# A change to a kernel

A Trainium2 kernel in Tile for eight cores. Each change is traced through the code before it is run; then its result is given, and at the end why.

## The reference

~~~python
import numpy as np
import jax
import jax.numpy as jnp
def _softmax(x, axis=-1):
    return jax.nn.softmax(x, axis=axis)
def _gelu(x):
    return jax.nn.gelu(x, approximate=True)
def _silu(x):
    return jax.nn.silu(x)
def _sigmoid(x):
    return jax.nn.sigmoid(x)
def _layernorm(x, axis=-1, eps=1e-05):
    m = jnp.mean(x, axis=axis, keepdims=True)
    v = jnp.var(x, axis=axis, keepdims=True)
    return (x - m) / jnp.sqrt(v + eps)
def _scatter_add(tgt, idx, src, axis=0):
    return tgt.at[idx].add(src)
def _segment_sum(src, seg, n):
    return jax.ops.segment_sum(src, seg, n)
kernel_name = 'mk_macaron_d1_jaxref_r4_230e6f'
def setup_float32(seed: int=0):
    np.random.seed(seed)
    _w = jnp.asarray
    def _L0_attn_setup():
        import jax, jax.numpy as jnp
        import numpy as np
        B, S, D, H = (2, 256, 256, 16)
        DK = D // H
        DE = D // 8
        SCALE = 1.0 / float(np.sqrt(DK))
        def _reference_tuple_inner(X, Wq, Wk, Wv, Wo, We):
            b, s, d = X.shape
            h, dk = (H, d // H)
            ctx = X @ We.T
            influence = jnp.einsum('bqe,bke->bqk', ctx, ctx)
            def heads(W):
                return (X @ W.T).reshape(b, s, h, dk).transpose(0, 2, 1, 3)
            Q, K, V = (heads(Wq), heads(Wk), heads(Wv))
            scores = jnp.einsum('bhqd,bhkd->bhqk', Q, K) * SCALE + 0.1 * influence[:, None]
            attn = jax.nn.softmax(scores, axis=-1)
            out = jnp.einsum('bhqk,bhkd->bhqd', attn, V)
            out = out.transpose(0, 2, 1, 3).reshape(b, s, d) @ Wo.T
            return (out, attn)
        key = jax.random.key(0)
        ks = jax.random.split(key, 6)
        p = lambda k, shape: jax.random.normal(k, shape, dtype=jnp.float32) * 0.02
        return {'X': jax.random.normal(ks[0], (B, S, D), dtype=jnp.float32), 'Wq': p(ks[1], (D, D)), 'Wk': p(ks[2], (D, D)), 'Wv': p(ks[3], (D, D)), 'Wo': p(ks[4], (D, D)), 'We': p(ks[5], (DE, D))}
    _L0_attn_in = _L0_attn_setup()
    def _L0_ffn_setup():
        import jax, jax.numpy as jnp
        import numpy as np
        BLOCK = 16
        _GRID = jnp.array([0.0, 0.5, 1.0, 1.5, 2.0, 3.0, 4.0, 6.0], dtype=jnp.float32)
        _MID = jnp.array([0.25, 0.75, 1.25, 1.75, 2.5, 3.5, 5.0], dtype=jnp.float32)
        def fp4_quant_dequant(x):
            shape = x.shape
            xb = x.reshape(shape[:-1] + (shape[-1] // BLOCK, BLOCK))
            scale = jnp.max(jnp.abs(xb), axis=-1, keepdims=True) / 6.0
            scale = jnp.maximum(scale, jnp.float32(1e-12))
            xn = xb / scale
            idx = jnp.searchsorted(_MID, jnp.abs(xn))
            q = _GRID[idx] * jnp.sign(xn) * scale
            return q.reshape(shape)
        def fp4_linear(x, w):
            xq = fp4_quant_dequant(x)
            wq = fp4_quant_dequant(w)
            return jnp.einsum('bsk,nk->bsn', xq, wq)
        key = jax.random.key(0)
        k1, k2, k3, k4 = jax.random.split(key, 4)
        H, I = (256, 704)
        x = jax.random.normal(k1, (4, 1024, H), dtype=jnp.float32)
        w_gate = jax.random.normal(k2, (I, H), dtype=jnp.float32) * 0.02
        w_up = jax.random.normal(k3, (I, H), dtype=jnp.float32) * 0.02
        w_down = jax.random.normal(k4, (H, I), dtype=jnp.float32) * 0.02
        return {'x': x, 'w_gate': w_gate, 'w_up': w_up, 'w_down': w_down}
    _L0_ffn_in = _L0_ffn_setup()
    _d = {'L0_attn_X': _L0_attn_in['X'], 'L0_attn_Wq': _L0_attn_in['Wq'], 'L0_attn_Wk': _L0_attn_in['Wk'], 'L0_attn_Wv': _L0_attn_in['Wv'], 'L0_attn_Wo': _L0_attn_in['Wo'], 'L0_attn_We': _L0_attn_in['We'], 'L0_ffn_w_gate': _L0_ffn_in['w_gate'], 'L0_ffn_w_up': _L0_ffn_in['w_up'], 'L0_ffn_w_down': _L0_ffn_in['w_down']}
    _x0 = _d['L0_attn_X']
    _d['L0_attn_X'] = jax.random.normal(jax.random.fold_in(jax.random.key(0), 1), (1, 4096, 256), dtype=_x0.dtype)
    del _x0
    return _d
def reference_float32(L0_attn_X, L0_attn_Wq, L0_attn_Wk, L0_attn_Wv, L0_attn_Wo, L0_attn_We, L0_ffn_w_gate, L0_ffn_w_up, L0_ffn_w_down):
    def _L0_attn_ref(X, Wq, Wk, Wv, Wo, We):
        import jax, jax.numpy as jnp
        import numpy as np
        B, S, D, H = (2, 256, 256, 16)
        DK = D // H
        DE = D // 8
        SCALE = 1.0 / float(np.sqrt(DK))
        def _reference_tuple_inner(X, Wq, Wk, Wv, Wo, We):
            b, s, d = X.shape
            h, dk = (H, d // H)
            ctx = X @ We.T
            influence = jnp.einsum('bqe,bke->bqk', ctx, ctx)
            def heads(W):
                return (X @ W.T).reshape(b, s, h, dk).transpose(0, 2, 1, 3)
            Q, K, V = (heads(Wq), heads(Wk), heads(Wv))
            scores = jnp.einsum('bhqd,bhkd->bhqk', Q, K) * SCALE + 0.1 * influence[:, None]
            attn = jax.nn.softmax(scores, axis=-1)
            out = jnp.einsum('bhqk,bhkd->bhqd', attn, V)
            out = out.transpose(0, 2, 1, 3).reshape(b, s, d) @ Wo.T
            return (out, attn)
        return _reference_tuple_inner(X, Wq, Wk, Wv, Wo, We)[0]
    def _L0_ffn_ref(x, w_gate, w_up, w_down):
        import jax, jax.numpy as jnp
        import numpy as np
        BLOCK = 16
        _GRID = jnp.array([0.0, 0.5, 1.0, 1.5, 2.0, 3.0, 4.0, 6.0], dtype=jnp.float32)
        _MID = jnp.array([0.25, 0.75, 1.25, 1.75, 2.5, 3.5, 5.0], dtype=jnp.float32)
        def fp4_quant_dequant(x):
            shape = x.shape
            xb = x.reshape(shape[:-1] + (shape[-1] // BLOCK, BLOCK))
            scale = jnp.max(jnp.abs(xb), axis=-1, keepdims=True) / 6.0
            scale = jnp.maximum(scale, jnp.float32(1e-12))
            xn = xb / scale
            idx = jnp.searchsorted(_MID, jnp.abs(xn))
            q = _GRID[idx] * jnp.sign(xn) * scale
            return q.reshape(shape)
        def fp4_linear(x, w):
            xq = fp4_quant_dequant(x)
            wq = fp4_quant_dequant(w)
            return jnp.einsum('bsk,nk->bsn', xq, wq)
        gate = fp4_linear(x, w_gate)
        y = fp4_linear(x, w_up)
        h = jax.nn.silu(gate) * y
        return fp4_linear(h, w_down)
    x = L0_attn_X
    x = x + 0.5 * _L0_ffn_ref(_layernorm(x, axis=-1), L0_ffn_w_gate, L0_ffn_w_up, L0_ffn_w_down)
    x = x + _L0_attn_ref(_layernorm(x, axis=-1), L0_attn_Wq, L0_attn_Wk, L0_attn_Wv, L0_attn_Wo, L0_attn_We)
    x = x + 0.5 * _L0_ffn_ref(_layernorm(x, axis=-1), L0_ffn_w_gate, L0_ffn_w_up, L0_ffn_w_down)
    return x
_drawn_inputs = setup_float32
def setup_float32(seed=0):
    import zlib
    import numpy as np
    out = dict(_drawn_inputs(seed))
    spreads = {}
    factors = {'L0_attn_Wq': 8.0,
     'L0_attn_Wk': 8.0,
     'L0_attn_Wv': 8.0,
     'L0_attn_Wo': 8.0,
     'L0_attn_We': 8.0}
    for name, (base, spread) in spreads.items():
        noise = np.random.default_rng([zlib.crc32(name.encode()), seed]).standard_normal(out[name].shape)
        drawn = base * np.exp(spread * noise) if base else spread * noise
        out[name] = jnp.asarray(drawn.astype(out[name].dtype))
    for name, factor in factors.items():
        out[name] = (out[name] * factor).astype(out[name].dtype)
    return out
def setup_inputs():
    return {k: jnp.asarray(v).astype(jnp.bfloat16) for k, v in setup_float32(0).items()}
def reference(**inputs):
    out = reference_float32(**{k: v.astype(jnp.float32) for k, v in inputs.items()})
    return jax.tree.map(lambda v: v.astype(jnp.bfloat16), out)
~~~

## The kernel

This version passes the check below.

~~~python
import math
import concourse.bass as bass
from concourse import mybir
F32 = mybir.dt.float32
BF = mybir.dt.bfloat16
I32 = mybir.dt.int32
I16 = mybir.dt.int16
OP = mybir.AluOpType
AF = mybir.ActivationFunctionType
AX = mybir.AxisListType
ALL = ("core_a", "core_b", "hbm")
GROUPS = [list(range(8))]
D = 256
INNER = 704
BLK = 16
NT = 4
SHARD = INNER // 8
HALF = INNER // 2
DEPTH = 64
SHIFT_ROW = 48
OCT = 128.0 / math.log(2.0)
SHIFT = 64.0
DVE_EVERY = 6
def input_shard_spec():
    return {
        "L0_attn_X": (None, ALL, None),
        "L0_attn_Wq": (ALL, None),
        "L0_attn_Wk": (ALL, None),
        "L0_attn_Wv": (ALL, None),
        "L0_ffn_w_gate": (ALL, None),
        "L0_ffn_w_up": (ALL, None),
        "L0_ffn_w_down": (ALL, None),
    }
def kernel(tc, ins, outs):
    nc = tc.nc
    x_in = ins["L0_attn_X"]
    out = outs[0]
    from contextlib import ExitStack
    with ExitStack() as ctx:
        const = ctx.enter_context(tc.tile_pool(name="const", bufs=1))
        big = ctx.enter_context(tc.tile_pool(name="big", bufs=1))
        work = ctx.enter_context(tc.tile_pool(name="work", bufs=4))
        small = ctx.enter_context(tc.tile_pool(name="small", bufs=8))
        ppool = ctx.enter_context(tc.tile_pool(name="ppool", bufs=16))
        ps_sc = ctx.enter_context(tc.tile_pool(name="ps_sc", bufs=3, space=bass.MemoryType.PSUM))
        ps_pv = ctx.enter_context(tc.tile_pool(name="ps_pv", bufs=1, space=bass.MemoryType.PSUM))
        ps_mi = ctx.enter_context(tc.tile_pool(name="ps_mi", bufs=1, space=bass.MemoryType.PSUM))
        def bc(ap, n):
            return ap.unsqueeze(2).to_broadcast([ap.shape[0], ap.shape[1], n])
        xraw = const.tile([128, NT, D], BF, name="xraw")
        xv = x_in[0, :, :].rearrange("(t p) d -> p t d", p=128)
        wraw = const.tile([128, 688], BF, name="wraw")
        nc.sync.dma_start(out=wraw[0:SHARD, 0:256], in_=ins["L0_ffn_w_gate"][:, :])
        nc.scalar.dma_start(out=wraw[0:SHARD, 256:512], in_=ins["L0_ffn_w_up"][:, :])
        nc.gpsimd.dma_start(out=xraw[:, 0, :], in_=xv[:, 0, :])
        nc.sync.dma_start(out=xraw[:, 1:NT, :], in_=xv[:, 1:NT, :])
        nc.scalar.dma_start(out=wraw[:, 512:688],
                            in_=ins["L0_ffn_w_down"][:, :].rearrange("n (q i) -> (n q) i", q=4))
        identf = const.tile([128, 128], F32, name="identf")
        nc.gpsimd.memset(identf[:], 1.0)
        nc.gpsimd.affine_select(out=identf[:], in_=identf[:], pattern=[[-1, 128]], base=0,
                                channel_multiplier=1, compare_op=OP.is_equal, fill=0.0)
        ident = const.tile([128, 128], BF, name="ident")
        nc.gpsimd.tensor_copy(ident[:], identf[:])
        nat = {}
        for nm in ("q", "k"):
            nat[nm] = const.tile([128, D], BF, name="nat" + nm)
            nc.gpsimd.memset(nat[nm][:], 0.0)
        for nm in ("q", "k"):
            w = ins["L0_attn_W" + nm]
            for h in range(2):
                nc.sync.dma_start(out=nat[nm][64 * h:64 * h + 16, :], in_=w[16 * h:16 * h + 16, :])
                nc.sync.dma_start(out=nat[nm][64 * h + 16:64 * h + 48, :], in_=ins["L0_attn_We"][:, :])
        natv = const.tile([32, D], BF, name="natv")
        nc.sync.dma_start(out=natv[:], in_=ins["L0_attn_Wv"][:, :])
        nato = const.tile([128, 2, D], BF, name="nato")
        nc.sync.dma_start(out=nato[:], in_=ins["L0_attn_Wo"][:, :].rearrange("(a p) d -> p a d", p=128))
        rowm = const.tile([1, 3, 128], F32, name="rowm")
        nc.gpsimd.memset(rowm[:], 0.0)
        for h in range(2):
            b = 64 * h
            nc.gpsimd.memset(rowm[:, 0, b:b + 16], 0.25 * OCT)
            nc.gpsimd.memset(rowm[:, 0, b + 16:b + 48], 0.1 * OCT)
            nc.gpsimd.memset(rowm[:, 1, b + SHIFT_ROW:b + SHIFT_ROW + 1], -SHIFT * OCT)
            nc.gpsimd.memset(rowm[:, 2, b + SHIFT_ROW:b + SHIFT_ROW + 2], 1.0)
        mhalf = const.tile([128, NT], F32, name="mhalf")
        nc.gpsimd.memset(mhalf[:], -0.5)
        ones = const.tile([128, 1], F32, name="ones")
        nc.gpsimd.memset(ones[:], 1.0)
        one1 = const.tile([1, 1], F32, name="one1")
        nc.gpsimd.memset(one1[:], 1.0)
        clk = {"pe": 0.0, "act": 0.0, "dve": 0.0, "pool": 0.0}
        LAT = {"pe": 0.2, "act": 0.2, "dve": 0.14, "pool": 0.2}
        cur = [None]
        chains = []
        class Chain:
            def __init__(self, g, pri, t=0.0, tol=0.02):
                self.g, self.pri, self.t, self.tol = g, pri, t, tol
                self.ended = False
                self.req = None
                self.resume()
            def resume(self):
                prev, cur[0] = cur[0], self
                try:
                    self.req = next(self.g)
                except StopIteration:
                    self.ended = True
                cur[0] = prev
            def start(self):
                if self.req[0] == "ev":
                    return math.inf
                at = max(self.t, clk[self.req[0]])
                for ring in self.req[2:]:
                    at = max(at, ring.free())
                return at
        in_order = [False]
        def spawn(g, pri, tol=0.02, at=None):
            if in_order[0]:
                for _ in g:
                    pass
                return
            t = at if at is not None else (cur[0].t if cur[0] else 0.0)
            chains.append(Chain(g, pri, t, tol))
        def now():
            return cur[0].t
        def delay(x):
            cur[0].t += x
        class Ring:
            def __init__(self, n):
                self.n, self.out = n, []
            def free(self):
                k = len(self.out) - self.n
                return -1.0 if k < 0 else math.inf if self.out[k] is None else self.out[k]
            def take(self):
                self.out.append(None)
                return len(self.out) - 1
            def give(self, k):
                self.out[k] = now()
            def live(self):
                return sum(x is None for x in self.out[-self.n:])
        sc_ring, pd_ring, p_ring, h_ring = Ring(3), Ring(6), Ring(12), Ring(5)
        class Lock:
            held, t = False, 0.0
        mi = Lock()
        def grab():
            yield ("ev", lambda: None if mi.held else mi.t)
            mi.held = True
        def drop():
            mi.held = False
            mi.t = now()
        marks = {}
        def mark(what):
            marks[what] = now()
        def need(what):
            yield ("ev", lambda: marks.get(what))
        def drive():
            while chains:
                chains.sort(key=lambda c: c.pri)
                for c in list(chains):
                    while not c.ended and c.req[0] == "ev":
                        t = c.req[1]()
                        if t is None:
                            break
                        c.t = max(c.t, t)
                        c.resume()
                chains[:] = [c for c in chains if not c.ended]
                if not chains:
                    return
                st = [(c.start(), c) for c in chains]
                at = min(x for x, _ in st)
                if at == math.inf:
                    raise RuntimeError("every chain waits: " + str([(c.pri, c.req) for c in chains]))
                first = next(c for x, c in st if x <= at + 1e-9)
                for x, c in st:
                    if c.req[0] == first.req[0] and x <= at + (c.tol if c.pri < first.pri - 0.05 else 0.02):
                        at, first = x, c
                        break
                e, cost = first.req[0], first.req[1]
                clk[e] = at + cost
                first.t = at + cost + LAT[e]
                first.resume()
                if first.ended:
                    chains.remove(first)
        attending, heavy = [False], [0]
        def moments(xs, tagp):
            T = len(xs)
            st = small.tile([128, T, 6], F32, name="ln_st" + tagp)
            mv = small.tile([128, T, 2], F32, name="ln_mv" + tagp)
            r = small.tile([128, T], F32, name="ln_r" + tagp)
            for i, xa in enumerate(xs):
                yield ("dve", 0.34)
                nc.vector.bn_stats(out=st[:, i, :], in_=xa)
            yield ("dve", 0.07 * T)
            for i in range(T):
                nc.vector.bn_aggr(out=mv[:, i, :], in_=st[:, i, :])
            yield ("pool", 0.9)
            nc.gpsimd.tensor_scalar(out=r[:], in0=mv[:, :, 1], scalar1=1e-5, scalar2=None, op0=OP.add)
            nc.gpsimd.tensor_tensor(out=r[:], in0=r[:], in1=mhalf[:, 0:T], op=OP.pow)
            return mv, r
        def normalize(xa, oa, mv, r, i):
            yield ("dve", 0.33)
            nc.vector.tensor_scalar(out=oa, in0=xa, scalar1=mv[:, i, 0:1], scalar2=r[:, i:i + 1],
                                    op0=OP.subtract, op1=OP.mult)
        def layernorm(xa, oa, tagp):
            mv, r = yield from moments([xa], tagp)
            yield from normalize(xa, oa, mv, r, 0)
        def quant(src, dst, N, floor, tagp, R=128):
            nb = N // BLK
            us = N / 960.0 + 0.065
            s3 = src.rearrange("p (b k) -> p b k", k=BLK)
            am = small.tile([R, nb], F32, name="q_am" + tagp)
            inv = small.tile([R, nb], F32, name="q_inv" + tagp)
            yield ("dve", us)
            nc.vector.tensor_reduce(out=am[:], in_=s3, axis=AX.X, op=OP.max, apply_absolute_value=True)
            yield ("dve", 0.08)
            nc.vector.tensor_scalar(out=am[:], in0=am[:], scalar1=1.0 / 6.0, scalar2=floor, op0=OP.mult, op1=OP.max)
            yield ("dve", nb * 8 / 960.0)
            nc.vector.reciprocal(inv[:], am[:])
            v = work.tile([R, N], F32, name="q_v" + tagp, bufs={"h": 5, "x": 4}.get(tagp, 1))
            c = work.tile([R, N], BF, name="q_c" + tagp, bufs={"h": 5, "x": 4}.get(tagp, 1))
            v3 = v[:].rearrange("p (b k) -> p b k", k=BLK)
            yield ("dve", us)
            nc.vector.scalar_tensor_tensor(out=v3, in0=s3, scalar=1.0 - 2.0 ** -22, in1=bc(inv[:], BLK),
                                           op0=OP.mult, op1=OP.mult)
            yield ("dve", us / 2 + 0.03)
            nc.vector.tensor_scalar(out=c[:].bitcast(I16), in0=v[:].bitcast(I16).rearrange("p (n w) -> p n w", w=2)[:, :, 1],
                                    scalar1=0x7F80, scalar2=None, op0=OP.bitwise_and)
            yield ("dve", us / 4 + 0.04)
            nc.vector.tensor_scalar(out=c[:], in0=c[:], scalar1=1.0, scalar2=1.5 * 2.0 ** 22, op0=OP.max, op1=OP.mult)
            yield ("dve", us)
            nc.vector.tensor_add(v[:], v[:], c[:])
            yield ("dve", us)
            nc.vector.tensor_sub(v[:], v[:], c[:])
            yield ("dve", us)
            nc.vector.tensor_mul(dst.rearrange("p (b k) -> p b k", k=BLK), v3, bc(am[:], BLK))
        GATHER = 4.2
        def gather(dst, src, pat, kind="repeat"):
            yield ("pool", GATHER)
            with tc.collective(replica_groups=GROUPS, shared_outs=[dst], sems=1) as cc:
                (recv,) = cc.sems
                inc = cc.remote_dma_broadcast_einops(dst, src, remote_sem=recv, **{kind: pat})
                cc.wait_inc(recv, inc, acquire=[dst])
        def evac(dst, src, cost):
            if attending[0]:
                yield ("dve", cost)
                nc.vector.tensor_copy(dst, src)
            else:
                yield ("act", cost)
                nc.scalar.copy(dst, src)
        wall = const.tile([128, 8, 608], BF, name="wall")
        wq = const.tile([128, 688], BF, name="wq")
        wsend = const.tile([128, 608], BF, name="wsend")
        nc.gpsimd.memset(wsend[:, 352:608], 0.0)
        def weights_in():
            yield from quant(wraw[0:SHARD, 0:512], wq[0:SHARD, 0:512], 512, 1e-12, "wi", SHARD)
            yield from grab()
            yield ("pe", 0.5)
            pw = ps_mi.tile([128, 352], BF, name="pw", tag="mi")
            for a in range(4):
                nc.tensor.transpose(pw[:, a * SHARD:(a + 1) * SHARD], wq[0:SHARD, a * 128:(a + 1) * 128],
                                    ident[0:SHARD, 0:SHARD])
            yield from evac(wsend[:, 0:352], pw[:, 0:352], 0.36)
            drop()
            yield from gather(wall[:, :, 0:352], wsend[:, 0:352], "R p f -> S p R f")
            mark("in")
        def weights_down():
            yield from quant(wraw[:, 512:688], wq[:, 512:688], 176, 1e-12, "wd")
            yield from grab()
            yield ("pe", 0.4)
            pw = ps_mi.tile([128, 256], BF, name="pw", tag="mi")
            for a in range(2):
                nc.tensor.transpose(pw[0:SHARD, a * 128:(a + 1) * 128],
                                    wq[:, 512 + a * SHARD:512 + (a + 1) * SHARD], ident[:])
            yield ("act", 0.35)
            for a in range(2):
                nc.scalar.copy(
                    wsend[0:SHARD, 352 + a * 128:352 + (a + 1) * 128].rearrange("p (q n) -> p n q", q=4),
                    pw[0:SHARD, a * 128:(a + 1) * 128].rearrange("p (n q) -> p n q", q=4))
            drop()
            yield from gather(wall[:, :, 352:608], wsend[:, 352:608], "R p f -> S p R f")
            mark("down")
        wT = {}
        wvT = const.tile([128, 2, 32], BF, name="wvT")
        woT = const.tile([128, 2, 256], BF, name="woT")
        qscale = const.tile([128, 1], F32, name="qscale")
        qbias = const.tile([128, 1], F32, name="qbias")
        kbias = const.tile([128, 1], F32, name="kbias")
        def attn_weights():
            yield from grab()
            yield ("pe", 1.2)
            psr = ps_mi.tile([128, 3], F32, name="psr", tag="mi")
            for i in range(3):
                nc.tensor.matmul(psr[:, i:i + 1], lhsT=rowm[:, i, :], rhs=one1[:], start=True, stop=True)
            yield ("act", 0.2)
            for i, dst in enumerate((qscale, qbias, kbias)):
                nc.scalar.copy(dst[:], psr[:, i:i + 1])
            drop()
            for nm in ("q", "k"):
                yield from grab()
                yield ("pe", 0.3)
                p = ps_mi.tile([128, 2, 128], BF, name="pwt", tag="mi")
                for a in range(2):
                    nc.tensor.transpose(p[:, a, :], nat[nm][:, a * 128:(a + 1) * 128], ident[:])
                yield ("act", 0.26)
                wT[nm] = const.tile([128, 2, 128], BF, name="wT" + nm)
                nc.scalar.copy(wT[nm][:], p[:])
                drop()
            yield from grab()
            yield ("pe", 0.3)
            p = ps_mi.tile([128, 2, 32], BF, name="pwt", tag="mi")
            for a in range(2):
                nc.tensor.transpose(p[:, a, :], natv[:, a * 128:(a + 1) * 128], ident[0:32, 0:32])
            yield ("act", 0.12)
            nc.scalar.copy(wvT[:], p[:])
            drop()
            yield from grab()
            yield ("pe", 0.5)
            p = ps_mi.tile([128, 2, 2, 128], BF, name="pwt", tag="mi")
            for a in range(2):
                for b in range(2):
                    nc.tensor.transpose(p[:, a, b, :], nato[:, b, a * 128:(a + 1) * 128], ident[:])
            yield ("act", 0.5)
            nc.scalar.copy(woT[:], p[:].rearrange("p a b n -> p a (b n)"))
            drop()
            mark("attn")
        def transpose2(src_bf, name):
            yield from grab()
            yield ("pe", 0.3)
            pt = ps_mi.tile([128, 2, 128], BF, name="pt2", tag="mi")
            for a in range(2):
                nc.tensor.transpose(pt[:, a, :], src_bf[:, a * 128:(a + 1) * 128], ident[:])
            xt = work.tile([128, 2, 128], BF, name=name)
            yield from evac(xt[:], pt[:], 0.24)
            drop()
            return xt
        def quant_x(xn, tagp):
            xq = work.tile([128, D], BF, name="xq")
            yield from quant(xn, xq[:], D, 1e-12, "x")
            return (yield from transpose2(xq, "xqT"))
        def ffn(xqT, xres, dst):
            yield from need("in")
            hT = work.tile([SHARD, 8, 128], BF, name="hT")
            ends = []
            def half(f, pri):
                yield ("pe", 0.8, sc_ring, h_ring)
                tk, hk = sc_ring.take(), h_ring.take()
                ps = ps_sc.tile([128, 2, 512], F32, name="sc")
                for gu in range(2):
                    for k in range(2):
                        nc.tensor.matmul(ps[:, gu, 0:HALF], lhsT=xqT[:, k, :],
                                         rhs=wall[:, 4 * f:4 * f + 4, (2 * gu + k) * SHARD:(2 * gu + k + 1) * SHARD],
                                         start=(k == 0), stop=(k == 1))
                th = work.tile([128, HALF], F32, name="th", bufs=5)
                yield ("act", 0.34)
                nc.scalar.activation(out=th[:], in_=ps[:, 0, 0:HALF], func=AF.Tanh, scale=0.5)
                yield ("dve", 0.43)
                nc.vector.scalar_tensor_tensor(out=th[:], in0=th[:], scalar=1.0, in1=ps[:, 0, 0:HALF],
                                               op0=OP.add, op1=OP.mult)
                yield ("dve", 0.43)
                nc.vector.tensor_mul(th[:], th[:], ps[:, 1, 0:HALF])
                sc_ring.give(tk)
                cur[0].pri = pri
                hq = work.tile([128, HALF], BF, name="hq", bufs=5)
                yield from quant(th[:], hq[:], HALF, 2e-12, "h")
                yield from grab()
                yield ("pe", 0.5)
                ph = ps_mi.tile([SHARD, 4, 128], BF, name="ph", tag="mi")
                for k in range(4):
                    nc.tensor.transpose(ph[:, k, :], hq[:, k * SHARD:(k + 1) * SHARD], ident[:])
                yield from evac(hT[:, 4 * f:4 * f + 4, :], ph[:], 0.4)
                drop()
                h_ring.give(hk)
                ends.append(now())
            for f in range(2):
                spawn(half(f, cur[0].pri + 0.01 * f - 0.02),
                      cur[0].pri + 0.01 * f - (4.0 if attending[0] else 0.02), cur[0].tol)
            yield ("ev", lambda: max(ends) if len(ends) == 2 else None)
            yield from need("down")
            yield from grab()
            yield ("pe", 1.4)
            po = ps_mi.tile([128, D], F32, name="po", tag="mi")
            for k in range(8):
                q, a = divmod(k, 2)
                nc.tensor.matmul(po[:], lhsT=hT[:, k, :],
                                 rhs=wall[0:SHARD, :, 352 + a * 128 + q * 32:352 + a * 128 + (q + 1) * 32],
                                 start=(k == 0), stop=(k == 7))
            yield ("dve", 0.34)
            nc.vector.scalar_tensor_tensor(out=dst, in0=po[:], scalar=0.25, in1=xres, op0=OP.mult, op1=OP.add)
            drop()
        xn1 = big.tile([128, NT, D], F32, name="xn1")
        x1 = [big.tile([128, D], F32, name=f"x1_{t}") for t in range(NT)]
        KT, QT, V = {}, {}, {}
        vts = []
        for t in range(NT):
            vt = big.tile([128, 8, 2, 32], BF, name=f"V{t}")
            nc.gpsimd.memset(vt[:], 1.0)
            vts.append(vt)
        first = []
        def moments_in():
            first.extend((yield from moments([xraw[:, t, :] for t in range(NT)], "r")))
            mark("moments")
        def stage1(t):
            yield from need("moments")
            yield from normalize(xraw[:, t, :], xn1[:, t, :], *first, t)
            xqT = yield from quant_x(xn1[:, t, :], "a")
            yield from ffn(xqT, xraw[:, t, :], x1[t][:])
            xb = work.tile([128, D], BF, name="xb")
            yield from layernorm(x1[t][:], xb[:], "b")
            xbT = yield from transpose2(xb, "xbT")
            xall = big.tile([128, 8, 2, 128], BF, name=f"xall{t}")
            yield from gather(xall[:].rearrange("p r a n -> p r (a n)"), xbT[:].rearrange("p a n -> p (a n)"),
                              "R p f -> S p R f")
            yield from need("attn")
            def project(nm):
                dst = big.tile([128, 2, 512], BF, name=f"{nm}T{t}")
                tk = None
                for c in range(2):
                    yield ("pe", 0.65) if c else ("pe", 0.65, sc_ring)
                    if not c:
                        tk = sc_ring.take()
                        ps = ps_sc.tile([128, 2, 512], F32, name="sc")
                    for k in range(2):
                        nc.tensor.matmul(ps[:, c, :], lhsT=wT[nm][:, k, :], rhs=xall[:, 4 * c:4 * c + 4, k, :],
                                         start=(k == 0), stop=(k == 1))
                for c in range(2):
                    act = not attending[0] and c == 0
                    yield ("act", 0.57) if act else ("dve", 0.62)
                    if nm == "q" and act:
                        nc.scalar.activation(out=dst[:, c, :], in_=ps[:, c, :], func=AF.Identity, scale=qscale[:],
                                             bias=qbias[:])
                    elif nm == "q":
                        nc.vector.tensor_scalar(out=dst[:, c, :], in0=ps[:, c, :], scalar1=qscale[:], scalar2=qbias[:],
                                                op0=OP.mult, op1=OP.add)
                    elif act:
                        nc.scalar.activation(out=dst[:, c, :], in_=ps[:, c, :], func=AF.Identity, bias=kbias[:])
                    else:
                        nc.vector.tensor_scalar(out=dst[:, c, :], in0=ps[:, c, :], scalar1=kbias[:], scalar2=None,
                                                op0=OP.add)
                sc_ring.give(tk)
                (KT if nm == "k" else QT)[t] = dst
                mark((nm, t))
            spawn(project("k"), cur[0].pri - 8.02, cur[0].tol)
            spawn(project("q"), cur[0].pri - 8.01, cur[0].tol)
            yield from grab()
            yield ("pe", 0.5)
            pv_ = ps_mi.tile([128, 8, 32], F32, name="pvp", tag="mi")
            for r in range(8):
                for k in range(2):
                    nc.tensor.matmul(pv_[:, r, :], lhsT=xall[:, r, k, :], rhs=wvT[:, k, :],
                                     start=(k == 0), stop=(k == 1))
            yield from evac(vts[t][:, :, :, 0:16], pv_[:].rearrange("p r (h e) -> p r h e", h=2), 0.33)
            drop()
            V[t] = vts[t]
            mark(("v", t))
        recs = const.tile([128, NT, 4, 4], F32, name="recs")
        flag = const.tile([1, 1], I32, name="flag")
        LEAST, MOST = 1e-33, 1e30
        def check_sums():
            for s in range(NT):
                yield from need(("sums", s))
            yield from need("last")
            rf = recs[:].rearrange("p s i j -> p (s i j)")
            ok = small.tile([128, 16 * NT], F32, name="ok", bufs=1)
            yield ("dve", 0.13)
            nc.vector.tensor_scalar(out=ok[:], in0=rf, scalar1=LEAST, scalar2=None, op0=OP.is_ge)
            yield ("dve", 0.13)
            nc.vector.scalar_tensor_tensor(out=ok[:], in0=rf, scalar=MOST, in1=ok[:], op0=OP.is_le, op1=OP.mult)
            okc = small.tile([128, 1], F32, name="okc", bufs=1)
            yield ("dve", 0.13)
            nc.vector.tensor_reduce(out=okc[:], in_=ok[:], axis=AX.X, op=OP.min)
            oks = small.tile([128, 16], BF, name="oks", bufs=1)
            yield ("dve", 0.08)
            nc.vector.tensor_copy(oks[:], okc[:].to_broadcast([128, 16]))
            oka = small.tile([128, 8, 16], BF, name="oka", bufs=1)
            yield from gather(oka[:], oks[:], "R p f -> S p R f")
            bad = small.tile([128, 1], F32, name="bad", bufs=1)
            yield ("dve", 0.2)
            nc.vector.tensor_reduce(out=bad[:], in_=oka[:].rearrange("p r f -> p (r f)"), axis=AX.X, op=OP.min)
            yield ("dve", 0.08)
            nc.vector.tensor_scalar(out=bad[:], in0=bad[:], scalar1=-1.0, scalar2=1.0, op0=OP.mult, op1=OP.add)
            yield from grab()
            yield ("pe", 0.3)
            pf = ps_mi.tile([1, 1], F32, name="pf", tag="mi")
            nc.tensor.matmul(pf[:], lhsT=bad[:], rhs=ones[:], start=True, stop=True)
            yield ("dve", 0.08)
            nc.vector.tensor_scalar(out=flag[:], in0=pf[:], scalar1=1.0, scalar2=None, op0=OP.min)
            drop()
        def stage2(s, pvs):
            yield from grab()
            yield ("pe", 1.0)
            pt = ps_mi.tile([128, 4, 4, 32], F32, name="pvt", tag="mi")
            for i in range(4):
                nc.tensor.transpose(pt[:, i, :, :].rearrange("p j e -> p (j e)"), pvs[:, i * 128:(i + 1) * 128], identf[:])
            rec = recs[:, s, :, :]
            os_ = work.tile([128, 8, 32], BF, name="os")
            yield ("dve", 0.17)
            nc.vector.reciprocal(rec, pt[:, :, :, 16])
            yield ("dve", 0.56)
            for c in range(2):
                for h in range(2):
                    j = 2 * c + h
                    nc.vector.tensor_mul(os_[:, 4 * c:4 * c + 4, 16 * h:16 * h + 16], pt[:, :, j, 0:16],
                                         bc(rec[:, :, j], 16))
            drop()
            mark(("sums", s))
            oa = work.tile([128, 8, 32], BF, name="oa")
            yield from gather(oa[:], os_[:], "R p S f -> S p R f", kind="rearrange")
            oT = yield from transpose2(oa[:].rearrange("p r f -> p (r f)"), "oT")
            yield from grab()
            yield ("pe", 0.5)
            po = ps_mi.tile([128, D], F32, name="po", tag="mi")
            for k in range(2):
                nc.tensor.matmul(po[:], lhsT=oT[:, k, :], rhs=woT[:, k, :], start=(k == 0), stop=(k == 1))
            heavy[0] += 1
            x2 = work.tile([128, D], F32, name="x2", bufs=2)
            yield ("dve", 0.34)
            nc.vector.tensor_add(x2[:], po[:], x1[s][:])
            drop()
            xn = work.tile([128, D], F32, name="xn", bufs=2)
            yield from layernorm(x2[:], xn[:], "c")
            if s == NT - 1:
                mark("last")
            xqT = yield from quant_x(xn[:], "b")
            yo = work.tile([128, D], BF, name="yo")
            yield from ffn(xqT, x2[:], yo[:])
            heavy[0] -= 1
            yall = work.tile([128, 8, D], BF, name="yall", bufs=1)
            yield from gather(yall[:], yo[:], "R p f -> S p R f")
            nc.sync.dma_start(
                out=out[0, :, :].rearrange("(r q p) d -> q p r d", q=NT, p=128)[s], in_=yall[:])
        pvt, count, taken = {}, {}, {0: 0.0}
        def take_pv(s):
            pvs = work.tile([128, 512], F32, name="pvs", bufs=2)
            yield ("dve", 0.6)
            nc.vector.tensor_copy(pvs[:], pvt[s][:])
            taken[s + 1] = now()
            spawn(stage2(s, pvs), 2.6 + 0.1 * s)
        def unit_pv(s, u, halves):
            t, r = divmod(u, 8)
            yield from need(("v", t))
            yield ("ev", lambda: taken.get(s))
            yield ("ev", lambda: max(x[1] for x in halves) if all(x[1] is not None for x in halves) else None)
            yield ("pe", 0.55)
            k = count.get(s, 0)
            count[s] = k + 1
            if k == 0:
                pvt[s] = ps_pv.tile([128, 512], F32, name="pv")
            for c in range(2):
                for h in range(2):
                    j = 2 * c + h
                    nc.tensor.matmul(pvt[s][32 * j:32 * j + 32, :], lhsT=V[t][:, r, h, :], rhs=halves[c][0](h),
                                     start=(k == 0), stop=(k == 31), tile_position=(0, 32 * j))
            for x in halves:
                x[2].give(x[3])
            if k == 31:
                spawn(take_pv(s), 0)
        def exp_act(sc, tk, half):
            yield ("act", 0.905, p_ring)
            half[2], half[3] = p_ring, p_ring.take()
            pt = ppool.tile([128, 2, 512], BF, name="P", bufs=12)
            nc.scalar.activation(out=pt[:], in_=sc[:], func=AF.Exp, scale=1.0 / OCT)
            sc_ring.give(tk)
            half[0] = lambda h: pt[:, h, :]
            half[1] = now()
        nd = [0]
        def exp_dve(sc, tk, half):
            yield ("dve", 1.15, pd_ring)
            half[2], half[3] = pd_ring, pd_ring.take()
            pt = ppool.tile([128, 1024], I16, name="Pd", bufs=6)
            nc.vector.tensor_scalar(out=pt[:], in0=sc[:].rearrange("p a n -> p (a n)"), scalar1=127.0 * 128.0,
                                    scalar2=0.0, op0=OP.add, op1=OP.max)
            sc_ring.give(tk)
            cur[0].pri = 2.5
            fr = ppool.tile([128, 1024], I16, name="fr", bufs=2)
            f2 = ppool.tile([128, 1024], BF, name="f2", bufs=2)
            yield ("dve", 0.34)
            nc.vector.tensor_scalar(out=fr[:], in0=pt[:], scalar1=127, scalar2=None, op0=OP.bitwise_and)
            yield ("dve", 0.34)
            nc.vector.tensor_scalar(out=f2[:], in0=fr[:], scalar1=-128.0, scalar2=0.3395 / 128.0, op0=OP.add,
                                    op1=OP.mult)
            yield ("dve", 0.6)
            nc.vector.tensor_mul(f2[:], f2[:], fr[:])
            yield ("dve", 0.6)
            nc.vector.tensor_add(pt[:], pt[:], f2[:])
            half[0] = lambda h: pt[:, h * 512:(h + 1) * 512].bitcast(BF)
            half[1] = now()
            nd[0] -= 1
        def scores():
            gap = 0
            for n in range(NT * 32):
                s, u = divmod(n, 32)
                t, r = divmod(u, 8)
                attending[0] = ("q", s) in marks and ("k", t) in marks
                yield from need(("q", s))
                yield from need(("k", t))
                attending[0] = True
                halves = [[None] * 4, [None] * 4]
                for c in range(2):
                    yield ("pe", 0.42, sc_ring)
                    tk = sc_ring.take()
                    sc = ps_sc.tile([128, 2, 512], F32, name="sc")
                    for h in range(2):
                        nc.tensor.matmul(sc[:, h, :],
                                         lhsT=KT[t][DEPTH * h:DEPTH * (h + 1), r // 4, (r % 4) * 128:(r % 4 + 1) * 128],
                                         rhs=QT[s][DEPTH * h:DEPTH * (h + 1), c, :], start=True, stop=True)
                    gap += 1
                    if gap >= (8 if heavy[0] else 4) and nd[0] < 2 and u < 29 and ("v", NT - 1) in marks:
                        gap = 0
                        nd[0] += 1
                        spawn(exp_dve(sc, tk, halves[c]), 0)
                    else:
                        spawn(exp_act(sc, tk, halves[c]), 0)
                spawn(unit_pv(s, u, halves), 1)
            attending[0] = False
        E = mybir.EngineType
        with tc.manual_schedule(engines={E.PE, E.Activation, E.DVE}):
            spawn(weights_in(), 1.8, 0.25)
            spawn(stage1(0), 2.0, 0.25)
            spawn(moments_in(), 1.7)
            spawn(attn_weights(), 2.05)
            spawn(weights_down(), 1.95)
            for t in range(1, NT):
                spawn(stage1(t), 2.1 + 0.1 * t)
            spawn(scores(), 0)
            spawn(check_sums(), 5.0)
            drive()
        def true_max():
            for h in range(2):
                rows = slice(DEPTH * h, DEPTH * (h + 1))
                m = work.tile([128, 32], F32, name="m", bufs=2)
                for s in range(NT):
                    for r in range(8):
                        mx = small.tile([128, NT], F32, name="mx")
                        for t in range(NT):
                            ps = ps_sc.tile([128, 2, 512], F32, name="sc")
                            for c in range(2):
                                nc.tensor.matmul(ps[:, c, :], lhsT=QT[s][rows, r // 4, (r % 4) * 128:(r % 4 + 1) * 128],
                                                 rhs=KT[t][rows, c, :], start=True, stop=True)
                            nc.vector.tensor_reduce(out=mx[:, t:t + 1], in_=ps[:].rearrange("p c n -> p (c n)"),
                                                    axis=AX.X, op=OP.max)
                        nc.vector.tensor_reduce(out=m[:, s * 8 + r:s * 8 + r + 1], in_=mx[:], axis=AX.X, op=OP.max)
                nc.vector.tensor_scalar(out=m[:], in0=m[:], scalar1=-1.0, scalar2=-SHIFT * OCT, op0=OP.mult, op1=OP.add)
                for i in range(2):
                    part = work.tile([128, 32], BF, name="part", bufs=2)
                    nc.vector.tensor_copy(part[:], m[:])
                    nc.vector.tensor_sub(m[:], m[:], part[:])
                    pt = ps_mi.tile([32, 128], BF, name="mT", tag="mi")
                    nc.tensor.transpose(pt[:], part[:], ident[:])
                    row = work.tile([32, 128], BF, name="row", bufs=2)
                    nc.vector.tensor_copy(row[:], pt[:])
                    at = DEPTH * h + SHIFT_ROW + i
                    for s in range(NT):
                        nc.sync.dma_start(out=QT[s][at:at + 1, :, :].rearrange("o c (r n) -> o (c r) n", n=128),
                                          in_=row[8 * s:8 * s + 8, :])
        redo = nc.values_load(flag[0:1, 0:1], min_val=0, max_val=1)
        with tc.If(redo > 0):
            in_order[0] = True
            cur[0] = Chain(iter(()), 0)
            true_max()
            pvt.clear()
            count.clear()
            for s in range(NT):
                for u in range(32):
                    t, r = divmod(u, 8)
                    halves = [[None] * 4, [None] * 4]
                    for c in range(2):
                        tk = sc_ring.take()
                        sc = ps_sc.tile([128, 2, 512], F32, name="sc")
                        for h in range(2):
                            nc.tensor.matmul(sc[:, h, :],
                                             lhsT=KT[t][DEPTH * h:DEPTH * (h + 1), r // 4, (r % 4) * 128:(r % 4 + 1) * 128],
                                             rhs=QT[s][DEPTH * h:DEPTH * (h + 1), c, :], start=True, stop=True)
                        spawn(exp_act(sc, tk, halves[c]), 0)
                    spawn(unit_pv(s, u, halves), 1)
~~~

## The check

Each version is built for the chip and then run in the instruction-level simulator with its race detector on. The run must end, and the outputs must be finite and agree with the reference within bounds. A version can fail by a data race, a semaphore race, a deadlock, NaN or inf, wrong values, a read of memory that it has not written, or a refusal by the build. The simulator fills memory that was never written with NaN and refuses most reads of bytes that still belong to an earlier tile. Tile gives a tile its slot at its first write; tiles of one tag take their slots in the order in which the code first writes them, while other ready work may be reordered; a deadlock over slots is found when the kernel is built.

## Change 1, to the kernel above

~~~diff
--- before.py
+++ after.py
@@ -19,7 +19,7 @@
 DEPTH = 64
 SHIFT_ROW = 48
 OCT = 128.0 / math.log(2.0)
-SHIFT = 64.0
+SHIFT = 70.0
 DVE_EVERY = 6
 def input_shard_spec():
     return {
@@ -494,7 +494,9 @@
             rec = recs[:, s, :, :]
             os_ = work.tile([128, 8, 32], BF, name="os")
             yield ("dve", 0.17)
-            nc.vector.reciprocal(rec, pt[:, :, :, 16])
+            nc.vector.tensor_scalar(out=rec, in0=pt[:, :, :, 16], scalar1=1e-37, scalar2=None, op0=OP.max)
+            yield ("dve", 0.13)
+            nc.vector.reciprocal(rec, rec)
             yield ("dve", 0.56)
             for c in range(2):
                 for h in range(2):
~~~

### Trace

1. Hunk by hunk.
 - Hunk 1: `SHIFT` goes from 64.0 to 70.0. It reaches `rowm[:, 1, b+48]`, hence `qbias`, row 48 of each head in `QT`, every score, and `true_max`'s bias.
 - Hunk 2: `reciprocal(rec, pt[...,16])` becomes a VectorE max with 1e-37 from PSUM tile `pvt` (tag `mi`) into `recs[:, s]`, a new `yield ("dve", 0.13)`, and an in-place reciprocal. No tile, tag, semaphore or collective is added.

2. Shift value through bf16. `rowm` is F32 and `psr` and `qbias` stay F32. `project("q")` writes `QT`, which is BF. 70 × 184.66 = 12926.5; bf16 spacing between 8192 and 16384 is 64, so row 48 holds -12928. Before, 11818.5 became -11840. `kbias` puts 1.0 in K rows 48 and 49, and row 49 of Q is 0, so each score of a head loses 12928 for every key. A common factor cancels in the softmax. Closed by `os_ = pt * rec`, numerator and sum sharing it.

3. Does the lower exponent underflow rows? Weights have deviation 0.16, so q and k entries are near 2.56. The QK part has deviation near 6.5 and the influence part near 3.7 off the diagonal; the diagonal gains about 21. Over 4096 keys a row maximum is roughly 15 to 50. With shift 70 the largest term is about e^-55 = 1e-24 or more, and the sum is at least that. bf16 and fp32 share the exponent range, down to about e^-87, so the terms that count stay normal.

4. DVE exponent, `scalar1=127.0*128.0, scalar2=0.0, op1=OP.max`. The integer is (s - 70)·184.66 + 16256, clamped at 0 when s is below about -18 (formerly about -24). Such a key against a row maximum of 15 weighs e^-33. At the clamp, `fr` = 0, `f2` = 0 and `pt` = 0, a finite bf16 zero. At integer 64, the correction is about -10.9, leaving a positive number. On the high side every value is smaller than before, so int16 has more room.

5. Does the range check trip? `MOST = 1e30` demands a sum of at least 1e-30 = e^-69, that is, a row maximum of roughly 1 or more. Estimated rows clear it by more than ten units. `LEAST = 1e-33` limits sums to 1e33, also far off. So `flag` should remain 0; if a row did miss, `true_max` rewrites rows 48 and 49 with -max - 70·OCT and the second pass gives sums at least about e^-70, or 4e-31, in the worst case.

6. Can that redo give a wrong result? Its output reads no `MOST` test again; P near e^-70 is normal bf16, the sum is above 1e-37, and the reciprocal 2.5e30 is finite. The tighter margin harms nothing.

7. Does the floor hide a bad row? A zero sum becomes 1e-37, reciprocal 1e37, which fails `is_le` 1e30 and still requests the redo. An infinite sum gives 0 and fails `LEAST`. A healthy sum of 1e-24 is untouched. 1e-37 is a normal fp32 value (smallest 1.18e-38).

8. Legality of the max. `pt[:, :, :, 16]` is [128,4,4] F32 in PSUM, one tensor input; `rec` is [128,4,4] F32 in SBUF. VectorE may read one PSUM input, as the Trainium skill's PSUM page states. Column 16 is V's 1.0 column, transposed by four PE transposes before.

9. In-place reciprocal: is the read of `rec` ordered after the max? The skill's VectorE page warns that DRAIN alone does not make a same-engine read-after-write safe. Here the two instructions name the same tile `recs`, and Tile tracks that dependency and emits the wait. `tc.manual_schedule` fixes order, with no printed line disabling waits. Input and output coincide element by element, so no shifted overlap occurs.

10. Does the new yield let another chain in wrongly? Between the two, the `mi` lock is still held: `drop()` comes after the multiplies, so no other chain writes an `mi` tile in between. Slice s of `recs` has only this writer; `check_sums` waits on `mark(("sums", s))`, set after the reciprocal. At s = 0 and s = 3 this is alike.

11. Deadlock by schedule drift? The chain holds one DVE request, which always becomes runnable, and then `drop()`. About 0.27 µs moves in the model can reorder neighbouring chains, but `sc`, `P`, `Pd` and `mi` are admitted through rings and the lock. `os_` gets its slot at the multiplies, later than both new instructions. No new circular wait shows. In the redo, yields are simply consumed.

12. Weighing: no fault was met. The riskiest access is the in-place read of `rec`, closed by its tracked tile dependency and the mark after it; a shifted schedule is the remaining doubt. Forecast: the version passes.

Verdict before the run: it passes the check (chance of passing: 90 in 100).

### Result

The version passed the check.

## Why change 1 passed

A near version produced NaN or inf:

~~~text
concourse.bass_interp.WorkerFailure: Worker process crashed during simulation: 1 (exit code 1), 2 (exit code 1), 3 (exit code 1), 4 (exit code 1), 5 (exit code 1), 6 (exit code 1), 7 (exit code 1), 8 (exit code 1)
Worker 1 raised bass_rust.NonfiniteError: dt.float32@sc_560_set:[[1024, 128], [1, 1024]]_acted has 131072 nonfinite elements, 100%
(The other workers' errors are in this exception's `raised`, and on stderr.)
~~~

From that version to this one:

~~~diff
--- before.py
+++ after.py
@@ -20,5 +20,5 @@
 SHIFT_ROW = 48
 OCT = 128.0 / math.log(2.0)
-SHIFT = -200.0
+SHIFT = 70.0
 DVE_EVERY = 6
 def input_shard_spec():
@@ -495,5 +495,7 @@
             os_ = work.tile([128, 8, 32], BF, name="os")
             yield ("dve", 0.17)
-            nc.vector.reciprocal(rec, pt[:, :, :, 16])
+            nc.vector.tensor_scalar(out=rec, in0=pt[:, :, :, 16], scalar1=1e-37, scalar2=None, op0=OP.max)
+            yield ("dve", 0.13)
+            nc.vector.reciprocal(rec, rec)
             yield ("dve", 0.56)
             for c in range(2):
~~~

`qbias` is built from `-SHIFT * OCT`, and the 1.0 rows of K add it to every score, so the constant cancels in the softmax only while `AF.Exp` stays in range.

In the near version, `SHIFT = -200.0` adds 200 × 184.665 = 36933, stored in bf16 as 36864, or about 199.6 after `scale=1.0 / OCT`. Fp32 overflows above about e^88.7, so every score above about -111 becomes infinite. The message reports 131072 = 128 × 1024 nonfinite elements, 100% of an `sc` activation. That is one whole `[128, 2, 512]` tile, and `exp_act` is the only activation that reads all of an `sc` tile: `Tanh` reads 352 columns of one half and `Identity` reads one half. The simulator stops at that activation, before any sum is checked, so `check_sums` and the redo never run.

`SHIFT = 70.0` subtracts instead: row 48 holds -12928. With row maxima estimated from the weights at 15 to 50, the largest terms lie between about e^-55 and e^-20: finite, normal, and with reciprocals of the sums, which are what `check_sums` tests, inside `LEAST` and `MOST`. The deciding rule is arithmetic from the code; the message confirms the overflow side.

The added floor of 1e-37 leaves such sums alone. Its in-place reciprocal names the same tile, and Tile orders dependent accesses of one tile.

On a chip. No chip run of this version is shown, and a pass in the simulator leaves that open.

The trace in hindsight. Steps 2 to 5 decided it: the shift cancels and the estimated sums lie far from both limits.

Step 5 is false in "gives sums at least about e^-70, or 4e-31". `true_max` measures scores already lowered by 12928, so `-max - SHIFT * OCT` nearly cancels that and writes about minus the unshifted maximum. The largest term is then about 1 and the sum about 1 or more. Step 6 repeats this in "P near e^-70" and "the reciprocal 2.5e30"; the reciprocal is at most about 1.

The redo path being needed was not shown by the result. The pass settles the doubt of step 11 about a shifted schedule in the simulator. The row maxima in step 3 were an estimate.

To carry over. When a softmax shift constant changes, follow its sign and size into the exponential's argument and check overflow there first, then underflow and the sum limits. A check on the sums runs too late to prevent an infinite exponential.
